# A change to a kernel

A Trainium2 kernel in raw Bass. Each change is traced through the code before it is run; then its result is given, and at the end why.

## The inputs

From the reference program:

~~~python
kernel_name = 'mk_decoder_preln_d2_seqx_r8_54b733'
~~~

The reference program's inputs, by name, type and shape:

~~~text
x: float32 [64, 64, 128]
ctx_1024: float32 [64, 64, 128]
mask_1x1xSxS2_bk0: bool [1, 1, 64, 64]
L0_attn_w_dw: float32 [128, 3]
L0_attn_w_pw: float32 [128, 128]
L0_attn_w_qkv: float32 [384, 128]
L0_attn_w_o: float32 [128, 128]
L0_attn_w_gate: float32 [128, 128]
L0_attn_b_gate: float32 [128]
L0_attn_ln_g: float32 [128]
L0_attn_ln_b: float32 [128]
L0_attn_w_moe_gate: float32 [4, 128]
L0_attn_w1: float32 [4, 512, 128]
L0_attn_b1: float32 [4, 512]
L0_attn_w2: float32 [4, 128, 512]
L0_attn_b2: float32 [4, 128]
L0_xattn_g1: float32 [128]
L0_xattn_b1: float32 [128]
L0_xattn_g2: float32 [128]
L0_xattn_b2: float32 [128]
L0_xattn_Wq: float32 [128, 1024]
L0_xattn_Wkv: float32 [128, 2048]
L0_xattn_Wout: float32 [1024, 128]
L0_ffn_router_w: float32 [8, 128]
L0_ffn_rg: float32 [8, 128, 512]
L0_ffn_ru: float32 [8, 128, 512]
L0_ffn_rd: float32 [8, 512, 128]
L0_ffn_sg: float32 [128, 1024]
L0_ffn_su: float32 [128, 1024]
L0_ffn_sd: float32 [1024, 128]
L1_attn_Wq: float32 [128, 128]
L1_attn_bq: float32 [128]
L1_attn_Wk: float32 [128, 128]
L1_attn_bk: float32 [128]
L1_attn_Wv: float32 [128, 128]
L1_attn_bv: float32 [128]
L1_attn_Wo: float32 [128, 128]
L1_attn_bo: float32 [128]
L1_xattn_Wq: float32 [128, 1024]
L1_xattn_Wk: float32 [128, 1024]
L1_xattn_Wv: float32 [128, 1024]
L1_xattn_Wo: float32 [1024, 128]
L1_xattn_rel_bias: float32 [16, 32]
L1_ffn_router_w: float32 [8, 128]
L1_ffn_router_b: float32 [8]
L1_ffn_expert_w: float32 [8, 128, 128]
L1_ffn_expert_b: float32 [8, 128]
~~~

## The kernel

This version passes the check below. Parts that the changes do not touch are left out, as marked.

~~~python
from contextlib import ExitStack
import concourse.bass as bass
from concourse import mybir
import numpy as np
F32 = mybir.dt.float32
U32 = mybir.dt.uint32
U8 = mybir.dt.uint8
ALU = mybir.AluOpType
ACT = mybir.ActivationFunctionType
AX = mybir.AxisListType
P = 128
D = 128
SEQ = 64
NSEQ = 64
TOKENS = NSEQ * SEQ
TILES = TOKENS // P
GT = 4
GROUPS = TILES // GT
GB = GT * P // SEQ
N = GT * P
H = 16
HP = H // 2
DH0 = D // H
DHX = 64
# ... lines 25 to 30 left out
CAP = max(int(1.25 * TOKENS / E1), 1)
# ... lines 32 to 38 left out
def stage_semaphore(nc, m, name):
    m.stage_semaphores.append(nc.alloc_semaphore(name=name))
    return m.stage_semaphores[-1]
# ... lines 42 to 45 left out
def over(ap, axis, count):
    shape = list(ap.shape)
    return ap.unsqueeze(axis).broadcast_to(shape[:axis] + [count] + shape[axis:])
def tiles_of(ap):
    return ap.rearrange("p (t n) -> p t n", n=P)
def seqs_of(ap):
    return ap.rearrange("p (b t) -> p b t", t=SEQ)
class Shared:
    pass
class NormSemaphores:
    def __init__(self, sem, name):
        self.sums = sem(name + "_sums")
        self.stats = sem(name + "_stats")
        self.var = sem(name + "_var")
        self.rstd = sem(name + "_rstd")
        self.normed = sem(name + "_normed")
def step_of(g, d):
    return g, d
def count(step, per, extra):
    g, d = step
    return per * g + (per * d + extra)
def reach(engine, sem, value):
    if not isinstance(value, int) or value > 0:
        engine.wait_ge(sem, value)
# ... lines 70 to 81 left out
def later(step, n):
    return step_of(step[0], step[1] + n)
def norm_stats(dve, m, step, src, sem, count_of_norms, before, tiles=2):
    total = tiles * count_of_norms
    for t in range(tiles):
        dve.bn_stats(m.bn[:, t, :], src(t)).then_inc(sem.sums, 1)
    dve.wait_ge(sem.sums, count(step, total, tiles * (before + 1)))
    dve.memset(m.spare[:], 0.0)
    for t in range(tiles):
        dve.bn_aggr(m.mean_var[:, t, :], m.bn[:, t, :]).then_inc(sem.stats, 1)
    dve.wait_ge(sem.stats, count(step, total, tiles * (before + 1)))
    dve.tensor_scalar(m.var_eps[:, 0:tiles], m.mean_var[:, 0:tiles, 1], LN_EPS, None, ALU.add).then_inc(sem.var, 1)
def norm_root(pool, m, step, sem, count_of_norms, before, tiles=2):
    pool.wait_ge(sem.var, count(step, count_of_norms, before + 1))
    pool.tensor_tensor(m.rstd[:, 0:tiles], m.var_eps[:, 0:tiles], m.minus_half[:, 0:tiles], ALU.pow).then_inc(sem.rstd, 1)
def norm_apply(dve, m, step, src, dst, sem, count_of_norms, before, tiles=2):
    dve.wait_ge(sem.rstd, count(step, count_of_norms, before + 1))
# ... lines 99 to 105 stand in the diff
    HIDS = E0 * F0
    OUTS = E0 * GT
    HL = HP // 2
    HALF = P // 2
    ROUNDS = GB // 2
    with ExitStack() as ctx:
        def sb(name, shape):
            return ctx.enter_context(nc.sbuf_tensor("la_" + name, shape, F32))
        def sem(name):
# ... lines 115 to 123 stand in the diff
        low = sb("low", [P, 2, N])
        phi = sb("phi", [P, 2, N])
        k_prefix = sb("k_prefix", [P, N])
        qk = sb("qk", [P, N])
# ... lines 128 to 144 left out
        FIRST, SECOND, THIRD, FOURTH = (m.bank(n) for n in range(4))
# ... lines 146 to 148 left out
        ln = NormSemaphores(sem, "ln")
        ln2 = NormSemaphores(sem, "ln2")
# ... lines 151 to 197 left out
        b2_added = sem("b2_added")
# ... lines 199 to 205 left out
        with nc.Block() as block:
            @block.sync
            def _(sp):
# ... lines 209 to 216 stand in the diff
                sp.dma_start(w["rel_bias"][:], dram["rel_bias"]).then_inc(m.loaded_biased, 16)
                sp.wait_ge(m.zeros_ready, 1)
# ... lines 219 to 222 left out
            def _(pe):
                pe.wait_ge(m.loaded_linear, 16)
                pe.wait_ge(m.ready_constants, m.ready_constants_all)
                def hidden(e, n):
# ... lines 227 to 232 stand in the diff
                def output(e, n, tiles):
                    if e is None:
# ... lines 235 to 268 left out
                def numerators(a, rd):
# ... lines 270 to 274 left out
                    for b in range(2):
                        at = SEQ * (2 * rd + b)
                        for up in range(2):
                            for j in range(J):
                                hp = 2 * j + up
# ... lines 280 to 285 stand in the diff
                        reach(pe, h2_ready, count(a, 1, 0))
                        for t in range(GT):
                            mm = pe.transpose(FIRST[:, P * t:P * t + P], xn[:, t, :], w["ident"][:])
# ... lines 289 to 291 left out
                    if a is not None:
                        pe.wait_ge(conv_part, count(a, 3, 3))
                        pe.matmul(SECOND, w["pw"][:], conv[:], start=True, stop=True).then_inc(pw_done, 1)
                    hidden(e, 4)
                    if a is not None:
                        pe.wait_ge(x1_ready, count(a, 1, 1))
                        for n, out in enumerate((FIRST, SECOND, THIRD, FOURTH)):
                            mm = pe.matmul(out, w["qk"][:, n, :], x1T[:], start=True, stop=True)
                        mm.then_inc(qk_done, 1)
                    for n in range(5, 8):
# ... lines 302 to 307 stand in the diff
                        for b in range(GB):
                            for par in range(2):
                                mm = pe.matmul(FIRST[SEQ * par:SEQ * par + SEQ, HP * DH0 * b:HP * DH0 * (b + 1)],
                                               x1T[:, SEQ * b:SEQ * b + SEQ], w["v0"][:, par, :], start=True, stop=True)
# ... lines 312 to 330 left out
                    if a is not None:
                        pe.wait_ge(delta_ready, count(a, 1, 1))
                        pe.wait_ge(den_ready, count(a, 1, 1))
                        pe.matmul(SECOND, w["gate"][:], delta[:], start=True, stop=True).then_inc(gate_done, 1)
                    numerators(a, 3)
                    hidden(e, 15)
# ... lines 337 to 350 stand in the diff
                        pe.wait_ge(ln2.normed, count(a, GT, GT))
                        for t in range(GT):
                            mm = pe.transpose(FIRST[:, P * t:P * t + P], xn2[:, t, :], w["ident"][:])
# ... lines 354 to 363 left out
            def _(act):
# ... lines 365 to 368 left out
                def activate(e, which):
                    if e is None:
                        return
                    for n in which:
# ... lines 373 to 375 left out
                        if n % F0 == 0:
# ... lines 377 to 382 stand in the diff
                        act.activation(hT[:], FIRST, ACT.Copy).then_inc(hT_ready, 1)
                    activate(e, range(8))
                    if e is not None:
                        act.wait_ge(gw_step, count(e, 5, 2))
                        act.activation(gw[:], gw[:], ACT.Exp).then_inc(gw_exp, 1)
# ... lines 388 to 393 stand in the diff
                        for par in range(2):
                            part = slice(SEQ * par, SEQ * par + SEQ)
                            src = FIRST[part].rearrange("p (b j u c) -> p b j u c", b=GB, u=2, c=DH0)
                            for up in range(2):
                                at = DH0 * (2 * up + par)
                                out = vheads[part].rearrange("p b (j u) f -> p b j u f", u=2)[:, :, :, up, at:at + DH0]
                                act.activation(out, src[:, :, :, up, :], ACT.Copy).then_inc(v_ready, 1)
                        act.wait_ge(phi_ready, count(a, 1, 1))
                        for par in range(2):
                            act.activation(kpar[:, :, par, :], seqs_of(phi[:, 1, :]), ACT.Copy,
                                           scale=w["parity"][:, par:par + 1]).then_inc(kpar_ready, 1)
                    activate(e, range(9, 16))
                    if a is not None:
                        act.wait_ge(gate_done, count(a, 1, 1))
                        act.activation(gate[:], SECOND, ACT.Tanh, bias=half_gate[:, 0:1], scale=0.5).then_inc(gate_ready, 1)
                        act.wait_ge(x2_turned, count(a, 1, 1))
                        act.activation(x2[:], tiles_of(FOURTH), ACT.Copy).then_inc(x2_ready, 1)
# ... lines 411 to 416 stand in the diff
                            .then_inc(h2_ready, 1)
                run_groups(act, body)
            @block.gpsimd
            def _(pool):
                pool.memset(vheads[:], 0.0).then_inc(zeroed, 1)
                pool.memset(delta[:], 0.0).then_inc(zeroed, 1)
                pool.wait_ge(m.ready_constants, m.ready_constants_all)
                pool.wait_ge(zeroed, 2)
# ... lines 425 to 430 stand in the diff
                    pool.tensor_tensor(seqs_of(delta[:])[:, :, 1:], x1[:, :, 1:], x1[:, :, :SEQ - 1],
                                       ALU.subtract).then_inc(delta_ready, 1)
                    if nxt is not None:
                        norm_root(pool, m, nxt, ln, 1, 0, GT)
# ... lines 435 to 447 left out
            def _(dve):
                dve.wait_ge(m.loaded_x, 16)
                def row(step):
                    return lambda t: m.X[:, bass.ds(count(step, GT, t), 1), :]
# ... lines 452 to 461 left out
                def body(a, e, nxt):
                    if a is not None:
                        dve.wait_ge(hT_ready, count(a, 1, 1))
                        h, y = seqs_of(hT[:]), seqs_of(conv[:])
                        dve.tensor_scalar(conv[:], hT[:], w["dw"][:, 2:3], None, ALU.mult).then_inc(conv_part, 1)
# ... lines 467 to 486 left out
                        if nxt is not None:
                            dve.wait_ge(hT_turned, count(a, 1, 1))
                            norm_apply(dve, m, nxt, row(nxt), lambda t: xn[:, t, :], ln, 1, 0, GT)
# ... lines 490 to 495 stand in the diff
                        dve.wait_ge(gw_step, count(e, 5, 3))
# ... lines 497 to 499 left out
                        dve.wait_ge(gw_step, count(e, 5, 5))
# ... lines 501 to 506 stand in the diff
                        dve.tensor_tensor_scan(k_prefix[:], w["not_first"][:], phi[:, 1, :], 0.0,
# ... lines 508 to 528 left out
                        dve.tensor_tensor(attnT[:], FIRST, rden[:], ALU.mult).then_inc(attn_ready, 1)
# ... lines 530 to 542 left out
                    if e is not None:
# ... lines 544 to 546 left out
                        dve.tensor_tensor(rows, tiles_of(THIRD), rows, ALU.add).then_inc(b2_added, 1)
                    if a is not None:
                        dve.wait_ge(logits_done, count(a, 1, 1))
                        lg = SECOND[:, 0:GT * E0].rearrange("p (t e) -> p t e", e=E0)
                        dve.tensor_reduce(top[:], lg, AX.X, ALU.max).then_inc(gw_step, 1)
# ... lines 552 to 555 left out
                norm_stats(dve, m, step_of(0, 0), row(step_of(0, 0)), ln, 1, 0, GT)
                norm_apply(dve, m, step_of(0, 0), row(step_of(0, 0)), lambda t: xn[:, t, :], ln, 1, 0, GT)
                dve.wait_ge(m.loaded_linear, 16)
                dve.wait_ge(m.ready_constants, m.ready_constants_all)
# ... lines 560 to 566 stand in the diff
    NS = 2 * P
    KEYS = 2 * SEQ
# ... lines 569 to 575 stand in the diff
    with ExitStack() as ctx:
        def sb(name, shape):
# ... lines 578 to 591 stand in the diff
        probsT = sb("probsT", [P, 2, UP * P])
        top = sb("top", [P, 4, UP])
        total = sb("total", [P, 4, UP])
# ... lines 595 to 608 stand in the diff
        q_ready = sem("q_ready")
        scores_done = sem("scores_done")
# ... lines 611 to 627 left out
        def exists(step):
            return not isinstance(step[0], int) or step[0] + step[1] >= 0
# ... lines 630 to 649 stand in the diff
                    for n, src in enumerate((cn, lat)):
                        for t in range(2):
                            mm = pe.transpose(bank(IN_BANK)[:, NS * n + P * t:NS * n + P * t + P], src[:, t, :],
                                              w["ident"][:])
                    mm.then_inc(kv_turned, 1)
                def turn_back(step, k):
                    pe.wait_ge(kvT_ready, count(step, 2, 2))
# ... lines 657 to 659 left out
                def projection(step, k, n):
                    if n == 0:
                        pe.wait_ge(kvT_ready, count(step, 2, 2))
# ... lines 663 to 696 left out
                def turn_share(share):
                    pe.wait_ge(lns.normed, count(share, 2, 2))
# ... lines 699 to 701 left out
                def body(step, k, ahead):
                    share = later(step, -LAG)
                    for s in range(UNITS if ahead >= 0 else 4):
# ... lines 705 to 722 left out
                            turn_back(later(step, 1), 1 - k)
                        if s == 7 and ahead >= 2:
# ... lines 725 to 750 stand in the diff
                def copy(step, k, n):
                    act.wait_ge(proj_done, count(step, PROJ, n + 1))
                    act.activation(qT[:, k, :, 2 * n:2 * n + 2, :].rearrange("p s a q -> p a s q"),
                                   bank(PROJ_BANK + n % 2).rearrange("p (a s q) -> p a s q", a=2, q=SEQ), ACT.Copy)\
                        .then_inc(q_ready, 1)
                def share_rows(share):
                    act.wait_ge(share_turned, count(share, 1, 1))
                    act.wait_ge(share_kept, count(share, 2, 2))
                    act.activation(shareT[:], tiles_of(bank(OUT_BANK)[:, NS:]), ACT.Copy).then_inc(shareT_ready, 1)
                def body(step, k, ahead):
                    share = later(step, -LAG)
                    for s in range(UNITS if ahead >= 0 else 4):
# ... lines 763 to 765 left out
                        if here and s >= 2 or before and s < 2:
# ... lines 767 to 769 left out
                            act.activation(probsT[:, u % 2], bank(TURN_BANK), ACT.Copy).then_inc(probsT_ready, 1)
# ... lines 771 to 774 left out
                        if here and s >= 3 or before and s < 3:
# ... lines 776 to 781 left out
                            act.activation(attnT[:, t, HP * half:HP * half + HP, SEQ * b:SEQ * b + SEQ],
                                           seqs_of(bank(ATTN_BANK)), ACT.Copy).then_inc(attn_ready, 1)
                        if ahead >= 1:
                            copy(later(step, 1), 1 - k, s)
# ... lines 786 to 800 stand in the diff
                def keep(share):
                    pool.wait_ge(shareT_ready, count(share, 1, 1))
# ... lines 803 to 807 left out
                def body(step, k, ahead):
                    for s in range(UNITS if ahead >= 0 else 1):
# ... lines 810 to 814 left out
                        if ahead >= 2 and s in (0, 1, 3):
                            norm_root(pool, m, later(step, 2), ln, NORMS, (0, 1, None, 2)[s])
                        if s == 3 and exists(later(step, -LAG)):
# ... lines 818 to 826 stand in the diff
                keep(step_of(0, STEPS - LAG))
# ... lines 828 to 834 stand in the diff
                    if part == 0:
                        dve.wait_ge(x_added, count(share, 1, 1))
                        dve.memset(m.spare[:], 0.0)
                        norm_stats(dve, m, share, rows, lns, 1, 0)
                    else:
                        reach(dve, share_turned, count(share, 1, 0))
                        dve.wait_ge(share_kept, count(share, 2, 2))
                        norm_apply(dve, m, share, rows, lambda t: share_n[:, t, :], lns, 1, 0)
# ... lines 843 to 865 stand in the diff
                        if here and s >= 1 or before and s < 1:
                            u = s - 1
                            dve.wait_ge(exp_ready, count(step, UNITS, u + 1))
                            dve.tensor_reduce(total[:, u % 4], probs[:, u % 4], AX.X, ALU.add).then_inc(sum_ready, 1)
                            dve.wait_ge(sum_ready, count(step, UNITS, u + 1))
                            dve.reciprocal(total[:, u % 4], total[:, u % 4]).then_inc(inverse_ready, 1)
                        if here:
                            scores = bank(s % 2).rearrange("p (h k) -> p h k", k=KEYS)
                            dve.wait_ge(scores_done, count(step, UNITS, s + 1))
                            dve.tensor_reduce(top[:, s % 4], scores, AX.X, ALU.max).then_inc(top_ready, 1)
# ... lines 876 to 879 left out
                        if s == 4 and before:
                            dve.wait_ge(out_done, count(step, 2, 0))
                            rows = m.X[:, bass.ds(count(step, 2, -2), 2), :]
# ... lines 883 to 898 stand in the diff
def routed_experts(nc, m):
    with ExitStack() as ctx:
        m.expert_weights = ctx.enter_context(nc.sbuf_tensor("expert_weights", [P, 2, 3 * FR * P], F32))
        m.expert_rows = ctx.enter_context(nc.sbuf_tensor("expert_rows", [P, 2, CT, D], F32))
        m.expert_loaded = [stage_semaphore(nc, m, "expert_loaded_" + name) for name in ("even", "odd")]
# ... lines 904 to 910 left out
def route_and_share(nc, m):
    w = m.w
    T = TILES
# ... lines 914 to 917 left out
    with ExitStack() as ctx:
        def sb(name, shape, dtype=F32):
            return ctx.enter_context(nc.sbuf_tensor("rt_" + name, shape, dtype))
        def sem(name):
            return stage_semaphore(nc, m, "rt_" + name)
# ... lines 923 to 930 left out
        first = sb("first", [P, T])
# ... lines 932 to 942 left out
        bank = m.bank
# ... lines 944 to 946 left out
        ln = NormSemaphores(sem, "ln")
# ... lines 948 to 964 left out
        with nc.Block() as block:
            @block.sync
            def _(sp):
                sp.dma_start(m.biased_weights[:], m.dram["biased"]).then_inc(m.loaded_biased, 16)
# ... lines 969 to 974 left out
            def _(pe):
                pe.wait_ge(m.loaded_shared, 32)
                def turn_last():
                    pe.wait_ge(ln.normed, LAST)
# ... lines 979 to 1052 left out
            def _(dve):
                def done(n):
# ... lines 1055 to 1199 left out
def run_experts(nc, m):
    HALF = CAP // 2
    UNITS = 2 * FR
    w = m.w
    with ExitStack() as ctx:
        def sb(name, shape):
            return ctx.enter_context(nc.sbuf_tensor("ex_" + name, shape, F32))
        def sem(name):
            return stage_semaphore(nc, m, "ex_" + name)
        gate_w, up_w, down_w = (m.expert_weights[:, :, FR * P * n:FR * P * (n + 1)].rearrange("p k (f c) -> p k f c", c=P)
                                for n in range(3))
        rows = m.expert_rows
# ... lines 1212 to 1215 left out
        bank = m.bank
# ... lines 1217 to 1311 left out
def biased_buffers(nc, m, ctx):
    b = Shared()
    INNER_TILES = 2
    def sb(name, shape, dtype=F32):
        return ctx.enter_context(nc.sbuf_tensor("ba_" + name, shape, dtype))
    def sem(name):
        return stage_semaphore(nc, m, "ba_" + name)
    b.scaled_mask = sb("scaled_mask", [P, SEQ])
    b.bias = sb("bias", [P, HP, SEQ])
    b.xn = sb("xn", [P, 4, D])
# ... lines 1322 to 1325 left out
    b.ln = NormSemaphores(sem, "ln")
# ... lines 1327 to 1334 left out
def causal_attention(nc, m, biased):
    w = m.w
    STEPS = TILES // 2
    NS = 2 * P
    SB = NS // SEQ
# ... lines 1340 to 1348 left out
    with ExitStack() as ctx:
        def sb(name, shape):
            return ctx.enter_context(nc.sbuf_tensor("ca_" + name, shape, F32))
        def sem(name):
            return stage_semaphore(nc, m, "ca_" + name)
# ... lines 1354 to 1356 left out
        xn = sb("xn", [P, 2, D])
# ... lines 1358 to 1371 left out
        bank = m.bank
        TURN_BANK, ATTN_BANK, QK_BANK, ROW_BANK = 4, 5, 6, 7
        ln = NormSemaphores(sem, "ln")
# ... lines 1375 to 1422 left out
        with nc.Block() as block:
# ... lines 1424 to 1440 left out
            def _(pe):
# ... lines 1442 to 1478 left out
                def next_inputs():
                    pe.wait_ge(biased.ln.normed, 2 * NEXT_NORMS)
                    pe.wait_ge(biased.proj_even, 6)
                    for n in range(2):
                        for t in range(2):
                            src = m.C[:, 2 + t, :] if n else biased.xn[:, t, :]
# ... lines 1485 to 1772 left out
                def row(step):
                    return lambda t: m.X[:, bass.ds(count(step, 2, t), 1), :]
# ... lines 1775 to 1799 left out
                def normed(step):
                    reach(dve, hT_turned, count(step, 1, 0))
                    norm_apply(dve, m, step, row(step), lambda t: xn[:, t, :], ln, 1, 0)
# ... lines 1803 to 1861 left out
def biased_attention(nc, m, b):
    w = m.w
    STEPS = TILES // 2
    NS = 2 * P
# ... lines 1866 to 1870 left out
    NORMS = 4
    LEAD = 3
    LAG = 2
    with ExitStack() as ctx:
        def sb(name, shape, dtype=F32):
            return ctx.enter_context(nc.sbuf_tensor("ba_" + name, shape, dtype))
        def sem(name):
            return stage_semaphore(nc, m, "ba_" + name)
        scaled_mask, bias, xn, inT = b.scaled_mask, b.bias, b.xn, b.inT
        topT = sb("topT", [P, 2, P])
        rows = sb("rows", [P, 2, D])
# ... lines 1882 to 1889 left out
        bank = m.bank
        TURN_BANK, ATTN_BANK, OUT_BANK = 7, 3, 5
        ln, bias_ready, in_turned, in_ready = b.ln, b.bias_ready, b.in_turned, b.in_ready
# ... lines 1893 to 1929 left out
        with nc.Block() as block:
            @block.tensor
            def _(pe):
                pe.wait_ge(m.loaded_biased, 32)
                pe.wait_ge(m.loaded_top, 16)
                def turn_inputs(step):
                    pe.wait_ge(ln.normed, count(step, NORMS, NORMS))
                    pe.wait_ge(rows_ready, count(step, 1, -1))
                    copied(pe, step, -2)
                    for n, src in enumerate((xn, rows)):
                        for t in range(2):
                            mm = pe.transpose(proj_bank(0)[:, NS * n + P * t:NS * n + P * t + P], src[:, t, :],
                                              w["ident"][:])
                    mm.then_inc(in_turned, 1)
# ... lines 1944 to 2052 left out
            def _(act):
                def inputs(step):
                    act.wait_ge(in_turned, count(step, 1, 1))
                    act.activation(inT[:].rearrange("p a n -> p (a n)"), proj_bank(0), ACT.Copy).then_inc(in_ready, 1)
# ... lines 2057 to 2098 left out
            def _(pool):
                pool.wait_ge(m.loaded_ctx, 16)
                def inputs(step):
                    norm_root(pool, m, step, ln, 1, 0, NORMS)
                    reach(pool, in_turned, count(step, 1, 0))
                    pool.tensor_copy(rows[:], m.C[:, bass.ds(count(step, 2, 0), 2), :]).then_inc(rows_ready, 1)
# ... lines 2105 to 2138 left out
            def _(dve):
                dve.wait_ge(m.loaded_top, 16)
                def row(step):
                    def tile(t):
                        src = later(step, -2 - LAG) if t >= 2 else step
                        if isinstance(step[0], int):
                            src = step_of(0, min(max(src[0] + src[1], 0), STEPS - 1))
                        return m.X[:, bass.ds(count(src, 2, t % 2), 1), :]
                    return tile
# ... lines 2148 to 2152 left out
                def normed(step, tiles):
                    top = later(step, -2 - LAG)
                    dve.wait_ge(ln.rstd, count(step, 1, 1))
                    if 0 in tiles:
                        if isinstance(step[0], int) and step[0] + step[1] >= STEPS:
                            return
                        reach(dve, in_turned, count(step, 1, 0))
                    if 2 in tiles and exists(top):
                        reach(dve, top_turned, count(top, 1, 0))
                    for t in tiles:
                        dve.tensor_scalar(xn[:, t, :], row(step)(t), m.mean_var[:, t, 0:1], m.rstd[:, t:t + 1],
                                          ALU.subtract, ALU.mult).then_inc(ln.normed, 1)
# ... lines 2165 to 2221 left out
def top_expert(nc, m):
# ... lines 2223 to 2225 left out
    with ExitStack() as ctx:
        def sb(name, shape, dtype=F32):
            return ctx.enter_context(nc.sbuf_tensor("te_" + name, shape, dtype))
        def sem(name):
            return stage_semaphore(nc, m, "te_" + name)
# ... lines 2231 to 2233 left out
        first = sb("first", [P, TILES])
# ... lines 2235 to 2239 left out
        bank = m.bank
# ... lines 2241 to 2259 left out
        with nc.Block() as block:
# ... lines 2261 to 2269 left out
            def _(pe):
# ... lines 2271 to 2289 left out
                def bias(g):
# ... lines 2291 to 2331 left out
            def _(pool):
                for n in range(TILES // 2):
# ... lines 2334 to 2343 left out
                    pool.tensor_tensor(m.X[:, t:t + 1, :], m.X[:, t:t + 1, :], buf[:, 0:1, :], ALU.add).then_inc(pool_added, 1)
            @block.vector
            def _(dve):
                def route():
                    lg = m.top_logits
                    dve.tensor_reduce(top[:], lg[:], AX.X, ALU.max).then_inc(routed, 1)
# ... lines 2350 to 2352 left out
                    dve.tensor_reduce(top[:], prob[:], AX.X, ALU.max).then_inc(routed, 1)
                    dve.tensor_reduce(total[:], prob[:], AX.X, ALU.add).then_inc(routed, 1)
# ... lines 2355 to 2361 left out
                    dve.tensor_reduce(first[:], prob[:], AX.X, ALU.max).then_inc(routed, 1)
                    dve.tensor_tensor(top[:], top[:], total[:], ALU.mult).then_inc(routed, 1)
                    dve.wait_ge(routed, 8)
                    dve.tensor_tensor(chosen[:], prob[:], over(first[:], 2, E1), ALU.is_equal).then_inc(reduced, 1)
# ... lines 2366 to 2369 left out
                def add_experts(n):
# ... lines 2371 to 2377 left out
                    row = m.X[:, t, :]
                    dve.tensor_tensor(row, row, summed[:, n % 2, :], ALU.add).then_inc(added, 1)
                route()
                for g in range(GROUPS):
# ... lines 2382 to 2385 left out
                    dve.tensor_tensor(rows, tiles_of(bank(BIAS_BANK + g % 2)), rows, ALU.add).then_inc(bias_added, 1)
# ... lines 2387 to 2403 left out
def decoder(nc, dram, out):
    with ExitStack() as ctx:
# ... lines 2406 to 2408 left out
        def sb(name, shape, dtype=F32):
            return ctx.enter_context(nc.sbuf_tensor(name, shape, dtype))
        def sem(name):
            return ctx.enter_context(nc.semaphore(name))
        m.X = sb("X", [P, TILES, D])
        m.C = sb("C", [P, TILES, D])
        m.ps = ctx.enter_context(nc.psum_tensor("ps", [P, 8, 512], F32))
        m.bank = lambda n: m.ps[:, n, :]
# ... lines 2417 to 2431 left out
        m.dram, m.out = dram, out
# ... lines 2433 to 2436 left out
        packed = {}
# ... lines 2438 to 2456 left out
        m.packed, m.zeros = packed, zeros
# ... lines 2458 to 2462 left out
        m.loaded_latent = sem("loaded_latent")
        m.loaded_ctx = sem("loaded_ctx")
        m.loaded_latent_all = 16
# ... lines 2466 to 2474 left out
        with nc.Block() as block:
            @block.sync
            def _(sp):
                x_rows = dram["x"].rearrange("(t p) d -> p t d", p=P)
                sp.dma_start(m.X[:, 0:GT, :], x_rows[:, 0:GT, :]).then_inc(m.loaded_x, 16)
                sp.dma_start(packed["constants"][:], dram["constants"]).then_inc(m.loaded_constants, 16)
                sp.dma_start(packed["linear"][:], dram["linear"]).then_inc(m.loaded_linear, 16)
                sp.dma_start(m.X[:, GT:, :], x_rows[:, GT:, :]).then_inc(m.loaded_x_rest, 16)
            @block.gpsimd
# ... lines 2484 to 2491 stand in the diff
            biased = biased_buffers(nc, m, both)
# ... lines 2493 to 2521 left out
def bucket_rows():
# ... lines 2523 to 2530 left out
    row = np.arange(P)[:, None, None]
# ... lines 2532 to 2588 left out
        rows = 1 if pack == "rows" else P
        arrays[pack] = np.concatenate([per[pack][name].reshape(rows, -1) for name, _ in parts], axis=1)
    return arrays
def kernel(**inputs):
# ... lines 2593 to 2597 left out
    dram = {name: nc.dram_tensor(name + "_dram", x.shape, mybir.dt.from_np(x.dtype), kind="ExternalInput").ap()
# ... lines 2599 to 2603 left out
~~~

## The check

Each version is built for the chip and then run in the instruction-level simulator with its race detector on. The run must end, and the outputs must be finite and agree with the reference within bounds. A version can fail by a data race, a semaphore race, a deadlock, NaN or inf, wrong values, a read of memory that it has not written, or a refusal by the build. The simulator fills memory that was never written with NaN and refuses most reads of bytes that still belong to an earlier tile. The race detector takes semaphore waits and drains, with what follows from them, as order. Queue order serves between TensorE's matmuls and transposes, except in the row-tile case below; on another engine it does not order a compute instruction's write after an earlier compute instruction's read, whatever the distance. It also counts as data races, when nothing orders them, two engines on one PSUM bank and 32-partition quadrant, reads included; two matmuls from different row tiles of one tiling mode into one bank and quadrant; and two Pool instructions in which different Q7 cores both read or both write the same 16 partitions, the cores being counted from each operand's start partition. A wait on an engine's compute instruction covers its earlier compute instructions. Most reads of SBUF or PSUM bytes last written under another tensor's name are refused, padding included.

## Change 1, to the kernel above

~~~diff
--- before.py
+++ after.py
@@ -99,7 +99,55 @@
     for t in range(tiles):
         dve.tensor_scalar(dst(t), src(t), m.mean_var[:, t, 0:1], m.rstd[:, t:t + 1],
                           ALU.subtract, ALU.mult).then_inc(sem.normed, 1)
-def linear_attention(nc, m):
+def latent_buffers(nc, m, ctx):
+    l = Shared()
+    l.SB = 2 * P // SEQ
+    l.NORMS = 3
+    l.FOLDS = 4
+    def sb(name, shape):
+        return ctx.enter_context(nc.sbuf_tensor("xa_" + name, shape, F32))
+    def sem(name):
+        return stage_semaphore(nc, m, "xa_" + name)
+    l.cn = sb("cn", [P, 2, D])
+    l.xn = sb("xn", [P, 2, D])
+    l.lat = sb("lat", [P, 2, D])
+    l.kvT = sb("kvT", [P, 2, l.SB, 2 * SEQ])
+    l.ln = NormSemaphores(sem, "ln")
+    l.kv_turned = sem("kv_turned")
+    l.kvT_ready = sem("kvT_ready")
+    l.qk_folded = sem("qk_folded")
+    l.qk_fold_ready = sem("qk_fold_ready")
+    l.vo_folded = sem("vo_folded")
+    l.vo_fold_ready = sem("vo_fold_ready")
+    l.qk_fold = m.packed["latent"][:, 4:4 + H * D].rearrange("p (h d) -> p h d", d=D)
+    l.vo_fold = m.packed["latent"][:, 4 + H * D:4 + 2 * H * D].rearrange("p (h d) -> p h d", d=D)
+    return l
+def latent_norm(dve, m, l, step, part):
+    def row(x):
+        return lambda t: x[:, bass.ds(count(step, 2, t), 1), :]
+    if part == 1:
+        reach(dve, l.kv_turned, count(step, 1, 0))
+        norm_apply(dve, m, step, row(m.C), lambda t: l.cn[:, t, :], l.ln, l.NORMS, 0)
+    if part == 2:
+        norm_apply(dve, m, step, row(m.X), lambda t: l.xn[:, t, :], l.ln, l.NORMS, 1)
+    if part == 4:
+        norm_apply(dve, m, step, lambda t: l.xn[:, t, :], lambda t: l.lat[:, t, :], l.ln, l.NORMS, 2)
+    if part == 0:
+        norm_stats(dve, m, step, row(m.C), l.ln, l.NORMS, 0)
+    if part == 1:
+        norm_stats(dve, m, step, row(m.X), l.ln, l.NORMS, 1)
+    if part == 3:
+        dve.wait_ge(l.ln.normed, count(step, 2 * l.NORMS, 4))
+        norm_stats(dve, m, step, lambda t: l.xn[:, t, :], l.ln, l.NORMS, 2)
+def latent_inputs(act, m, l, step, k, bank):
+    NS = 2 * P
+    act.wait_ge(l.kv_turned, count(step, 1, 1))
+    for n in range(2):
+        act.activation(l.kvT[:, k, :, SEQ * n:SEQ * n + SEQ],
+                       seqs_of(bank[:, NS * n:NS * n + NS]), ACT.Identity,
+                       bias=m.w["x_affine"][:, 2 * n + 1:2 * n + 2], scale=m.w["x_affine"][:, 2 * n:2 * n + 1])\
+            .then_inc(l.kvT_ready, 1)
+def linear_attention(nc, m, latent):
     w = m.w
     J = H // 4
     FJ = D // J
@@ -115,9 +163,9 @@
             return stage_semaphore(nc, m, "la_" + name)
         xn = sb("xn", [P, GT, D])
         hT = sb("hT", [P, N])
-        conv = sb("conv", [P, N])
+        conv = latent.kvT[:, 0].rearrange("p s n -> p (s n)")
         x1T = sb("x1T", [P, N])
-        delta = sb("delta", [P, N])
+        delta = latent.kvT[:, 1].rearrange("p s n -> p (s n)")
         by_cos = sb("by_cos", [P, 2, N])
         by_sin = sb("by_sin", [P, 2, N])
         rot = sb("rot", [P, 2, N])
@@ -209,8 +257,8 @@
                 packed, dram = m.packed, m.dram
                 sp.dma_start(packed["moe"][:], dram["moe"]).then_inc(m.loaded_moe, 16)
                 sp.dma_start(packed["rows"][:], dram["rows"]).then_inc(m.loaded_moe, 16)
+                sp.dma_start(packed["latent"][:], dram["latent"]).then_inc(m.loaded_latent, 16)
                 sp.dma_start(m.C[:], dram["ctx"].rearrange("(t p) d -> p t d", p=P)).then_inc(m.loaded_ctx, 16)
-                sp.dma_start(packed["latent"][:], dram["latent"]).then_inc(m.loaded_latent, 16)
                 sp.dma_start(packed["later_constants"][:], dram["later_constants"]).then_inc(m.loaded_shared, 16)
                 sp.dma_start(packed["shared"][:], dram["shared"]).then_inc(m.loaded_shared, 16)
                 sp.dma_start(packed["causal"][:], dram["causal"]).then_inc(m.loaded_causal, 16)
@@ -227,6 +275,7 @@
                     if e is not None:
                         if is_first(e) and n == 0:
                             pe.wait_ge(m.loaded_moe, 32)
+                            pe.wait_ge(latent.vo_fold_ready, latent.FOLDS)
                         reach(pe, hid_ready, count(e, HIDS, n - 1))
                         pe.matmul(HIDDEN[n % 2], w["w1"][:, n // F0, n % F0, :], h2T[:], start=True, stop=True)\
                             .then_inc(hid_done, 1)
@@ -280,6 +329,22 @@
                                 mm = pe.matmul(FIRST[FJ * j:FJ * j + FJ, at:at + SEQ], vheads[:, 2 * rd + b, hp, :],
                                                scores[:, rd % 2, hp // HL, b, hp % HL, :], start=(up == 0), stop=(up == 1))
                     mm.then_inc(num_done, 1)
+                def fold(left, right, done, free):
+                    for n in range(latent.FOLDS // 2):
+                        if free is not None:
+                            pe.wait_ge(free, 2 * n + 2)
+                        for i in range(4):
+                            for par in range(2):
+                                rows = slice(HALF * par, HALF * par + HALF)
+                                mm = pe.matmul(m.bank(4 + 2 * n + par)[:, P * i:P * i + P], left[rows, 4 * n + i, :],
+                                               right[rows, 4 * n + i, :], start=True, stop=True)
+                        mm.then_inc(done, 1)
+                def turn_latent(step, out):
+                    pe.wait_ge(latent.ln.normed, count(step, 2 * latent.NORMS, 2 * latent.NORMS))
+                    for n, src in enumerate((latent.cn, latent.lat)):
+                        for t in range(2):
+                            mm = pe.transpose(out[:, P * (2 * n + t):P * (2 * n + t) + P], src[:, t, :], w["ident"][:])
+                    mm.then_inc(latent.kv_turned, 1)
                 def body(a, e, nxt):
                     if a is not None:
                         pe.wait_ge(ln.normed, count(a, GT, GT))
@@ -302,6 +367,8 @@
                         hidden(e, n)
                     output(e, 0, (0, 1))
                     output(e, 0, (2, 3))
+                    if a is None:
+                        turn_latent(step_of(0, 0), FIRST)
                     hidden(e, 8)
                     if a is not None:
                         pe.wait_ge(rope_part, count(a, 2, 2))
@@ -337,14 +404,21 @@
                     if a is not None:
                         pe.wait_ge(attn_ready, count(a, 1, 1))
                         pe.matmul(THIRD, w["o0"][:], attnT[:], start=True, stop=True).then_inc(out_done, 1)
+                    if e is None:
+                        pe.wait_ge(m.loaded_latent, m.loaded_latent_all)
+                        fold(w["xqT"], w["xkT"], latent.qk_folded, None)
                     output(e, 2, (0, 1))
                     if a is not None:
                         pe.wait_ge(x2T_ready, count(a, 1, 1))
                         for t in range(GT):
                             mm = pe.transpose(FOURTH[:, P * t:P * t + P], x2T[:, P * t:P * t + P], w["ident"][:])
                         mm.then_inc(x2_turned, 1)
+                    if e is None:
+                        fold(w["xvT"], w["xo"], latent.vo_folded, latent.qk_fold_ready)
                     turn_gates(e)
                     output(e, 2, (2, 3))
+                    if a is None:
+                        turn_latent(step_of(0, 1), FOURTH)
                     output(e, 3, (0, 1))
                     output(e, 3, (2, 3))
                     if a is not None:
@@ -377,6 +451,12 @@
                             reach(act, expert_done, count(e, 2 * E0, 2 * (n // F0) - 2))
                         act.activation(hid[:, n // F0 % 2, n % F0, :], HIDDEN[n % 2], ACT.Silu,
                                        bias=w["b1"][:, n:n + 1]).then_inc(hid_ready, 1)
+                def copy_fold(fold, done, ready):
+                    heads = fold.rearrange("p (g i a) d -> p g a i d", i=4, a=2)
+                    for g in range(2):
+                        act.wait_ge(done, 2 if ready is latent.qk_fold_ready else g + 1)
+                        for par in range(2):
+                            act.activation(heads[:, g, par], tiles_of(m.bank(4 + 2 * g + par)), ACT.Copy).then_inc(ready, 1)
                 def body(a, e, nxt):
                     if a is not None:
                         act.wait_ge(hT_turned, count(a, 1, 1))
@@ -388,6 +468,8 @@
                     if a is not None:
                         act.wait_ge(low_ready, count(a, 1, 1))
                         act.activation(low[:], low[:], ACT.Exp).then_inc(exp_ready, 1)
+                    if a is None:
+                        latent_inputs(act, m, latent, step_of(0, 0), 0, FIRST)
                     activate(e, range(8, 9))
                     if a is not None:
                         act.wait_ge(v_done, count(a, 1, 1))
@@ -411,6 +493,11 @@
                     if e is not None:
                         act.wait_ge(gw_turned, count(e, 1, 1))
                         act.activation(gwT[:], THIRD[0:GT * E0, 0:P], ACT.Copy).then_inc(gwT_ready, 1)
+                    if e is None:
+                        copy_fold(latent.qk_fold, latent.qk_folded, latent.qk_fold_ready)
+                        copy_fold(latent.vo_fold, latent.vo_folded, latent.vo_fold_ready)
+                    if a is None:
+                        latent_inputs(act, m, latent, step_of(0, 1), 1, FOURTH)
                     if a is not None:
                         act.wait_ge(h2_turned, count(a, 1, 1))
                         act.activation(h2T[:], FIRST, ACT.Identity, bias=w["ln_b"][:, 0:1], scale=w["ln_g"][:, 0:1])\
@@ -425,6 +512,9 @@
                 norm_root(pool, m, step_of(0, 0), ln, 1, 0, GT)
                 def body(a, e, nxt):
                     if a is None:
+                        for first in range(2):
+                            for n in range(latent.NORMS):
+                                norm_root(pool, m, step_of(0, first), latent.ln, latent.NORMS, n)
                         return
                     pool.wait_ge(x1_ready, count(a, 1, 1))
                     x1 = seqs_of(x1T[:])
@@ -490,6 +580,11 @@
                         dve.wait_ge(exp_ready, count(a, 1, 1))
                         dve.scalar_tensor_tensor(out=phi[:], in0=rot[:], scalar=0.0, in1=low[:],
                                                  op0=ALU.max, op1=ALU.add).then_inc(phi_ready, 1)
+                    if a is None:
+                        dve.wait_ge(m.loaded_ctx, 16)
+                        dve.wait_ge(b2_added, 1)
+                        for part in range(5):
+                            latent_norm(dve, m, latent, step_of(0, 0), part)
                     if e is not None:
                         dve.wait_ge(gw_exp, count(e, 1, 1))
                         dve.tensor_reduce(gsum[:], gw[:], AX.X, ALU.add).then_inc(gw_step, 1)
@@ -501,6 +596,8 @@
                         dve.wait_ge(x2_added, count(e, 1, 1))
                     if a is None:
                         add_expert(e, 0)
+                        for part in range(5):
+                            latent_norm(dve, m, latent, step_of(0, 1), part)
                         add_expert(e, 1)
                     else:
                         dve.wait_ge(phi_ready, count(a, 1, 1))
@@ -560,7 +657,7 @@
                 dve.tensor_scalar(half_gate[:], w["b_gate"][:], 0.5, None, ALU.mult).then_inc(half_ready, 1)
                 run_groups(dve, body)
                 dve.wait_ge(b2_added, GROUPS)
-def latent_attention(nc, m):
+def latent_attention(nc, m, latent):
     w = m.w
     STEPS = TILES // 2
     SB = 2 * P // SEQ
@@ -569,7 +666,6 @@
     UNITS = 8
     UP = HP // 2
     PROJ = HP
-    FOLDS = 4
     NORMS = 3
     LEAD = 2
     LAG = 2
@@ -578,14 +674,10 @@
             return ctx.enter_context(nc.sbuf_tensor("xa_" + name, shape, F32))
         def sem(name):
             return stage_semaphore(nc, m, "xa_" + name)
-        qk_fold = sb("qk_fold", [P, H, D])
-        vo_fold = sb("vo_fold", [P, H, D])
-        cn = sb("cn", [P, 2, D])
+        qk_fold, vo_fold = latent.qk_fold, latent.vo_fold
+        cn, xn, lat, kvT = latent.cn, latent.xn, latent.lat, latent.kvT
         share_n = sb("share_n", [P, 2, D])
         shareT = sb("shareT", [P, 2, P])
-        xn = sb("xn", [P, 2, D])
-        lat = sb("lat", [P, 2, D])
-        kvT = sb("kvT", [P, 2, SB, KEYS])
         kv = sb("kv", [P, 2, SB, D])
         qT = sb("qT", [P, 2, SB, H, SEQ])
         probs = sb("probs", [P, 4, UP, KEYS])
@@ -595,14 +687,8 @@
         attnT = sb("attnT", [P, 2, H, P])
         bank = m.bank
         TURN_BANK, ATTN_BANK, OUT_BANK, PROJ_BANK, IN_BANK = 2, 3, 4, 5, 7
-        ln = NormSemaphores(sem, "ln")
+        ln, kv_turned, kvT_ready = latent.ln, latent.kv_turned, latent.kvT_ready
         lns = NormSemaphores(sem, "lns")
-        qk_folded = sem("qk_folded")
-        qk_fold_ready = sem("qk_fold_ready")
-        vo_folded = sem("vo_folded")
-        vo_fold_ready = sem("vo_fold_ready")
-        kv_turned = sem("kv_turned")
-        kvT_ready = sem("kvT_ready")
         kv_turned_back = sem("kv_turned_back")
         kv_ready = sem("kv_ready")
         proj_done = sem("proj_done")
@@ -630,20 +716,9 @@
         def unit(u):
             n = u % UNITS
             return n // 2, n % 2
-        def fold_part(fold, n):
-            return fold[:].rearrange("p (g i a) d -> p a g i d", i=4, a=2)[:, n // 2, n % 2]
         with nc.Block() as block:
             @block.tensor
             def _(pe):
-                pe.wait_ge(m.loaded_latent, m.loaded_latent_all)
-                def fold(left, right, done):
-                    for i in range(4):
-                        for n in range(FOLDS):
-                            par, hp = n // 2, 4 * (n % 2) + i
-                            rows = slice(DHX * par, DHX * par + DHX)
-                            mm = pe.matmul(bank(n)[:, P * i:P * i + P], left[rows, hp, :], right[rows, hp, :],
-                                           start=True, stop=True)
-                    mm.then_inc(done, 1)
                 def turn_inputs(step):
                     pe.wait_ge(ln.normed, count(step, 2 * NORMS, 2 * NORMS))
                     reach(pe, kv_ready, count(step, 1, 0))
@@ -725,26 +800,12 @@
                             turn_inputs(later(step, 2))
                         if s == 7:
                             project(step, 0)
-                fold(w["xqT"], w["xkT"], qk_folded)
-                turn_inputs(step_of(0, 0))
-                pe.wait_ge(qk_fold_ready, FOLDS)
-                fold(w["xvT"], w["xo"], vo_folded)
                 for n in range(PROJ):
                     projection(step_of(0, 0), 0, n)
                 turn_back(step_of(0, 0), 0)
-                turn_inputs(step_of(0, 1))
-                pe.wait_ge(vo_fold_ready, FOLDS)
                 run_steps(pe, STEPS, body, lead=LEAD)
             @block.scalar
             def _(act):
-                act.wait_ge(m.loaded_latent, m.loaded_latent_all)
-                def inputs(step, k):
-                    act.wait_ge(kv_turned, count(step, 1, 1))
-                    for n in range(2):
-                        act.activation(kvT[:, k, :, SEQ * n:SEQ * n + SEQ],
-                                       seqs_of(bank(IN_BANK)[:, NS * n:NS * n + NS]), ACT.Identity,
-                                       bias=w["x_affine"][:, 2 * n + 1:2 * n + 2], scale=w["x_affine"][:, 2 * n:2 * n + 1])\
-                            .then_inc(kvT_ready, 1)
                 def rows(step, k):
                     act.wait_ge(kv_turned_back, count(step, 1, 1))
                     act.activation(kv[:, k].rearrange("p s d -> p (s d)"), bank(IN_BANK), ACT.Copy).then_inc(kv_ready, 1)
@@ -786,15 +847,10 @@
                         if s == 4 and ahead >= 1:
                             rows(later(step, 1), 1 - k)
                         if s == 7 and ahead >= 2:
-                            inputs(later(step, 2), k)
-                act.wait_ge(qk_folded, 1)
-                for n in range(FOLDS):
-                    act.activation(fold_part(qk_fold, n), tiles_of(bank(n)), ACT.Copy).then_inc(qk_fold_ready, 1)
-                inputs(step_of(0, 0), 0)
+                            latent_inputs(act, m, latent, later(step, 2), k, bank(IN_BANK))
                 for n in range(PROJ):
                     copy(step_of(0, 0), 0, n)
                 rows(step_of(0, 0), 0)
-                inputs(step_of(0, 1), 1)
                 run_steps(act, STEPS, body, lead=LEAD)
             @block.gpsimd
             def _(pool):
@@ -818,9 +874,6 @@
                             keep(later(step, -LAG))
                         if s == 5 and not is_first(step):
                             norm_root(pool, m, later(step, -1), lns, 1, 0)
-                for first in range(2):
-                    for n in range(NORMS):
-                        norm_root(pool, m, step_of(0, first), ln, NORMS, n)
                 pool.tensor_copy(m.pool_spare[:, 0, :], m.minus_half[:]).then_inc(keep_begun, 1)
                 pool.tensor_copy(m.pool_spare[:, 1, :], m.minus_half[:]).then_inc(share_kept, 2)
                 run_steps(pool, STEPS, body, lead=LEAD)
@@ -828,7 +881,6 @@
                 pool.wait_ge(share_kept, 2 * STEPS)
             @block.vector
             def _(dve):
-                dve.wait_ge(m.loaded_ctx, 16)
                 def normed_share(share, part):
                     def rows(t):
                         return m.X[:, bass.ds(count(share, 2, t), 1), :]
@@ -843,23 +895,6 @@
                         at = bass.ds(count(share, 2, 0), 2)
                         dve.tensor_copy(m.share_var[:, at], m.mean_var[:, 0:2, 1]).then_inc(noted, 1)
                         dve.tensor_copy(m.share_rstd[:, at], m.rstd[:, 0:2]).then_inc(noted, 1)
-                def normed(step, part):
-                    def row(x):
-                        return lambda t: x[:, bass.ds(count(step, 2, t), 1), :]
-                    if part == 1:
-                        reach(dve, kv_turned, count(step, 1, 0))
-                        norm_apply(dve, m, step, row(m.C), lambda t: cn[:, t, :], ln, NORMS, 0)
-                    if part == 2:
-                        norm_apply(dve, m, step, row(m.X), lambda t: xn[:, t, :], ln, NORMS, 1)
-                    if part == 4:
-                        norm_apply(dve, m, step, lambda t: xn[:, t, :], lambda t: lat[:, t, :], ln, NORMS, 2)
-                    if part == 0:
-                        norm_stats(dve, m, step, row(m.C), ln, NORMS, 0)
-                    if part == 1:
-                        norm_stats(dve, m, step, row(m.X), ln, NORMS, 1)
-                    if part == 3:
-                        dve.wait_ge(ln.normed, count(step, 2 * NORMS, 4))
-                        norm_stats(dve, m, step, lambda t: xn[:, t, :], ln, NORMS, 2)
                 def body(step, k, ahead):
                     for s in range(UNITS if ahead >= 0 else 5):
                         here, before = ahead >= 0, not is_first(step)
@@ -883,16 +918,9 @@
                             dve.tensor_tensor(rows, bank(OUT_BANK)[:, 0:NS].rearrange("p (t n) -> p t n", n=P), rows,
                                               ALU.add).then_inc(x_added, 1)
                         if ahead >= 2 and s < 5:
-                            normed(later(step, 2), s)
+                            latent_norm(dve, m, latent, later(step, 2), s)
                         if here and before and s in (5, 6):
                             normed_share(later(step, -1), s - 5)
-                for first in range(2):
-                    for part in range(5):
-                        normed(step_of(0, first), part)
-                    if first == 0:
-                        dve.wait_ge(vo_folded, 1)
-                        for n in range(FOLDS):
-                            dve.tensor_copy(fold_part(vo_fold, n), tiles_of(bank(n))).then_inc(vo_fold_ready, 1)
                 run_steps(dve, STEPS, body, lead=LEAD)
                 dve.wait_ge(x_added, STEPS)
                 dve.wait_ge(noted, 2 * (STEPS - 1))
@@ -2484,8 +2512,10 @@
             def _(pool):
                 pool.memset(zeros[:], 0.0).then_inc(m.zeros_ready, 1)
                 pool.memset(m.minus_half[:], -0.5).then_inc(power_ready, 1)
-        linear_attention(nc, m)
-        latent_attention(nc, m)
+        with ExitStack() as first:
+            latent = latent_buffers(nc, m, first)
+            linear_attention(nc, m, latent)
+            latent_attention(nc, m, latent)
         routed_experts(nc, m)
         reuse_semaphores(nc, m)
         with ExitStack() as both:
~~~

### Trace

1. The hunks in the diff's order.
 - `latent_buffers`: new `cn`, `xn`, `lat`, `kvT`, semaphores; `qk_fold` and `vo_fold` become views of `m.packed["latent"]`. `latent_norm` and `latent_inputs` are moved out as functions.
 - `conv` and `delta` become views of `kvT[:, 0]` and `kvT[:, 1]`.
 - sync: `latent` is loaded before `ctx`.
 - PE: `hidden` gains a wait on `vo_fold_ready`; `fold` (banks 4 to 7) and `turn_latent` (FIRST, FOURTH) are added.
 - ACT: `copy_fold`, `latent_inputs` at two places.
 - Pool and DVE: norm roots and norms of steps 0 and 1 in the tail body (`a is None`).
 - `latent_attention`: its prologue of folds, norms, turns and inputs goes, with the waits on `loaded_latent`, `loaded_ctx`, `qk_fold_ready`, `vo_fold_ready`.
 - `decoder`: an outer ExitStack.

2. Shapes of the aliases. `l.SB` = 256 // 64 = 4, so `kvT[:, 0]` is 4 x 128 = 512 columns, equal to N = 512 for `conv`; `delta` is the same. The tensor behind both is `xa_kvT`, so no read meets another tensor's name. The pool's `memset(delta[:], 0.0)` fills all 512 columns of half 1.

3. Could the tail's `latent_inputs` overwrite a `conv` still in use? The last reader on PE is `pe.matmul(SECOND, w["pw"][:], conv[:], ...)` of the last group; `turn_latent(step_of(0, 0), FIRST)` stands later on PE's queue, and ACT waits on `kv_turned` at 1. Matmuls complete in program order, so that wait covers the pw matmul, and the DVE's writes precede it through `conv_part`. `delta` is read by the gate matmul of the last group, earlier still than `kv_turned` = 2. Any use of `delta` by the DVE is in left-out lines.

4. Norm semaphores. Step (0,0): total = 6, sums 2, 4, 6; step (0,1): `count` gives 6 + 2 = 8 and on. The pool makes `sem.var` waits 1 to 6. `latent_norm` part 1 of step 1 has `reach(dve, l.kv_turned, 1)`, which PE meets after `output(e, 0, (2, 3))`, before `hidden(e, 8)`. DVE has done `add_expert(e, 0)` by then. No cycle shows here. X tiles 0 to 3 are group 0, covered by `dve.wait_ge(b2_added, 1)`; C by `loaded_ctx`.

5. Fold schedule in the first body (`e is None`). PE: `fold(w["xqT"], w["xkT"], latent.qk_folded, None)`. n = 0 writes banks 4 (rows 0-63) and 5 (rows 64-127), then n = 1 banks 6 and 7. So the two row tiles never share a bank. `qk_folded` reaches 2. ACT's `copy_fold` comes after its `x2_ready` copy, whose input PE turns between the two folds; PE's vo fold waits on `free` at 2 and then 4. ACT raises `qk_fold_ready` by 2 per g. No deadlock. Whether banks 4 to 7 have other readers in that body depends on left-out lines.

6. Head order: `"p (g i a) d -> p g a i d"` with i = 4, a = 2 gives head 8g + 2i + a. PE puts pair 4n + i, half par in bank 4 + 2n + par, so head 2(4n + i) + par = 8n + 2i + par. They agree.

7. Which bytes do the folds now land on? `qk_fold` is columns 4 to 2052 of the packed tensor, `vo_fold` 2052 to 4100. `x_affine` takes four columns (indices 0 to 3). Each weight indexed `[rows, 4 * n + i, :]` has 8 x 128 = 1024 columns, so xqT, xkT, xvT, xo together are 4096. The packing list is left out, but four weights plus four affine columns fill exactly 4 + 4096 = 4100, and qk is folded first, so its area has to be the xqT/xkT bytes, or xvT and xo would be destroyed before their fold. The vo area is then the xvT/xo bytes.

8. Is the qk overwrite ordered? Copy g = 0 writes heads 0 to 7, 1024 columns, one entire weight. It waits for `done` at 2, so both PE groups have finished reading xqT and xkT. Ordered.

9. Is the vo overwrite ordered? `act.wait_ge(done, 2 if ready is latent.qk_fold_ready else g + 1)` gives 1 for g = 0. ACT then writes heads 0, 2, 4, 6 (par 0) and 1, 3, 5, 7 (par 1): columns 2052 to 3076, the whole of one of the two vo weights. PE group n = 1 reads pairs 4 to 7 of both: `left[rows, 4 + i, :]` and `right[rows, 4 + i, :]`. Those are columns 512 to 1023 of each weight, that is, head slots 4 to 7 of the area written.

10. Does another wait order them? PE's n = 1 starts after `qk_fold_ready` = 4, raised by ACT's fourth qk copy. ACT's next instruction is the vo copy of g = 0, which needs only `vo_folded` = 1. PE's n = 0 could run from `qk_fold_ready` = 2, so it has probably finished already. ACT's copy and PE's eight n = 1 matmuls then start from the same event with nothing between them. `vo_folded` = 2 is raised only by the last n = 1 matmul, and is waited for only at g = 1. The Trainium skill's overview says engines run in parallel and meet only through semaphores, so a PE read and an ACT write of one SBUF range are left open. Swapping xvT and xo in the pack changes nothing, since n = 1 reads both.

11. Remaining places. `hidden` waits for `vo_fold_ready` at 4, before banks 4 and up are reused; FIRST and FOURTH in the tail are read by ACT through `kv_turned`. The removed `loaded_latent` wait on ACT is implied by PE's wait and the folds. Entering `latent_attention`, the kvT reads still wait on `kvT_ready`. PSUM copies on ACT of fp32 are legal.

12. Weighing. The aliasing of kvT and the tail norms close. The vo copy of g = 0 does not: it overwrites weight columns that PE's second vo group reads, with no semaphore between. Missing packing lines leave a small doubt. The forecast is a data race in SBUF in the first body; wrong folded heads would be its consequence only.

Verdict before the run: it fails with a data race (chance of passing: 6 in 100).

### Result

The version failed with a data race.

~~~text
RaceCondition: Single-core race (core 0)
WRITE(pack_latent) without proper synchronization with prior op READ(pack_latent) which is PE instruction #137, but this WRITE is only synchronized with PE instructions through #136.
Prior Instruction I-252 :  PE Matmult wait:S[xa_qk_fold_ready]>=4 out=[dt.float32@ps_set+3072:[[4096, 128], [1, 128]]] in=[dt.float32@pack_latent_set+3588:[[4100, 64], [1, 128]], dt.float32@pack_latent_set+2564:[[4100, 64], [1, 128]]] start_tensor_calc=True stop_tensor_calc=True tile_size=(64, 128) tile_position=(0, 0) 
Current Instruction I-1245 : ACT Activation wait:S[xa_vo_folded]>=1 out=[dt.float32@pack_latent_set+2052:[[4100, 128], [256, 4], [1, 128]]] in=[dt.float32@ps_set+2048:[[4096, 128], [1, 512]], 0, 1, 0] func=ActivationFunctionType.Copy  update:S[xa_vo_fold_ready]++1
~~~

## Trying a fix

Steps 9 and 10 found this: ACT's copy to `pack_latent` offset 2052 waits only for `xa_vo_folded` 1, covering PE #136, while #137 reads offsets 3588 and 2564; 2564 is 2052 + 512. A repair can hold that copy until `vo_folded` is 2.

~~~diff
--- before.py
+++ after.py
@@ -455,5 +455,5 @@
                     heads = fold.rearrange("p (g i a) d -> p g a i d", i=4, a=2)
                     for g in range(2):
-                        act.wait_ge(done, 2 if ready is latent.qk_fold_ready else g + 1)
+                        act.wait_ge(done, 2)
                         for par in range(2):
                             act.activation(heads[:, g, par], tiles_of(m.bank(4 + 2 * g + par)), ACT.Copy).then_inc(ready, 1)
~~~

The second increment sits on PE's last vo matmul, so all reads of both vo weights precede either copy. PE's second vo group needs only `qk_fold_ready` at 4, which ACT raises before the new wait, so no cycle arises; counts and space are unchanged. What remains is a fault hidden behind this one, such as a left-out DVE use of `delta` or of banks 4 to 7. That risk looks modest. Chance of passing: 88 in 100.

The patched version passed the check.

The patched version passed the simulator's check but was not run on a chip. The patch cures the fault: both vo copies now follow PE's last vo matmul. It gives up only the permission for the first vo copy to overlap PE's second vo group. The qk copies already waited for 2, so no other copy in `copy_fold` needs mending. The doubts about left-out uses of `delta` and banks 4 to 7 brought no failure.

## Why change 1 failed

A copy that overwrites weights needs a wait that covers every matmul reading them, not only those that filled the copied bank. Matmuls complete in program order, as the Trainium skill's TensorE page has it, so an increment on the last one serves. Before the change, `vo_fold` had its own tensor, and `vo_folded` rose once, after all sixteen matmuls.

The Trainium skill's overview calls unsynced concurrent access to one memory a real hazard; on a chip PE could take overwritten weights (not run).

The trace in hindsight. The forecast before the run was right, and steps 9 and 10 decided it. Step 7 inferred the packing, whose lines are left out; the message bears it out with a row of 4100 columns and weight reads inside the vo area. Step 11's "before banks 4 and up are reused" rested on left-out lines for `HIDDEN`. Steps 3 and 5 left open other users of `delta` and of banks 4 to 7; the patched version, which keeps those lines, passed in the simulator.

To carry over. When a result is moved onto the bytes of its own inputs, check that each copy back waits for the last matmul that reads any part of the overwritten columns, not just for the group that made the copied result.
